# Start-up reordering in a three-stage software pipeline: input and weight load order, placement of two weight splits, and TensorE warm-up matmuls

A Trainium2 kernel in raw Bass, reviewed for correctness before it was run.

## The reference

~~~python
import numpy as np
import jax
import jax.numpy as jnp
def _softmax(x, axis=-1):
    return jax.nn.softmax(x, axis=axis)
def _gelu(x):
    return jax.nn.gelu(x, approximate=True)
def _silu(x):
    return jax.nn.silu(x)
def _sigmoid(x):
    return jax.nn.sigmoid(x)
def _layernorm(x, axis=-1, eps=1e-05):
    m = jnp.mean(x, axis=axis, keepdims=True)
    v = jnp.var(x, axis=axis, keepdims=True)
    return (x - m) / jnp.sqrt(v + eps)
def _scatter_add(tgt, idx, src, axis=0):
    return tgt.at[idx].add(src)
def _segment_sum(src, seg, n):
    return jax.ops.segment_sum(src, seg, n)
kernel_name = 'mk_macaron_d1_jaxref_r4_d825e9'
def setup_inputs(seed: int=0):
    np.random.seed(seed)
    _w = jnp.asarray
    def _L0_attn_setup():
        import jax, jax.numpy as jnp
        import numpy as np
        NUM_HEADS = 8
        CHUNK = 64
        def _retention(q, k, v):
            B, Hn, L, DK = q.shape
            DV = v.shape[-1]
            C = CHUNK
            N = L // C
            dt = q.dtype
            gamma = (1.0 - jnp.exp2(-5.0 - jnp.arange(Hn, dtype=jnp.float32))).astype(dt)
            q = q * DK ** (-0.5)
            idx = jnp.arange(C)
            diff = idx[:, None] - idx[None, :]
            D = jnp.where(diff >= 0, gamma[:, None, None] ** diff, 0.0).astype(dt)
            decay_q = (gamma[:, None] ** (idx[None, :] + 1)).astype(dt)
            decay_k = (gamma[:, None] ** (C - 1 - idx[None, :])).astype(dt)
            decay_s = (gamma ** C).astype(dt)
            def to_chunks(x):
                return jnp.moveaxis(x.reshape(B, Hn, N, C, -1), 2, 0)
            qs, ks, vs = map(to_chunks, (q, k, v))
            def step(S, x):
                qc, kc, vc = x
                attn = jnp.einsum('bhid,bhjd->bhij', qc, kc) * D
                o_intra = jnp.einsum('bhij,bhje->bhie', attn, vc)
                o_inter = jnp.einsum('bhid,bhde->bhie', qc * decay_q[None, :, :, None], S)
                S_new = decay_s[None, :, None, None] * S + jnp.einsum('bhjd,bhje->bhde', kc * decay_k[None, :, :, None], vc)
                return (S_new, o_intra + o_inter)
            S0 = jnp.zeros((B, Hn, DK, DV), dt)
            _, o = jax.lax.scan(step, S0, (qs, ks, vs))
            return jnp.moveaxis(o, 0, 2).reshape(B, Hn, L, DV)
        def _xavier(key, fan_in, fan_out, gain=2 ** (-2.5)):
            limit = gain * np.sqrt(6.0 / (fan_in + fan_out))
            return jax.random.uniform(key, (fan_in, fan_out), jnp.float32, -limit, limit)
        key = jax.random.key(seed)
        k0, k1, k2, k3, k4 = jax.random.split(key, 5)
        B, L, D = (2, 1024, 256)
        return {'hidden_states': jax.random.normal(k0, (B, L, D), jnp.float32), 'rel_pos': jnp.zeros((1,), jnp.float32), 'Wq': _xavier(k1, D, D), 'Wk': _xavier(k2, D, D), 'Wv': _xavier(k3, D, D), 'Wo': _xavier(k4, D, D)}
    _L0_attn_in = _L0_attn_setup()
    def _L0_ffn_setup():
        import jax, jax.numpy as jnp
        import numpy as np
        DIM = 256
        def _reference_tuple_inner(x, W_r, W_k, W_v, mu_r, mu_k):
            B, T, C = x.shape
            x_prev = jnp.concatenate([jnp.zeros((B, 1, C), x.dtype), x[:, :-1, :]], axis=1)
            xr = mu_r * x + (1.0 - mu_r) * x_prev
            xk = mu_k * x + (1.0 - mu_k) * x_prev
            r = jax.nn.sigmoid(jnp.einsum('btc,dc->btd', xr, W_r))
            k = jnp.einsum('btc,dc->btd', xk, W_k)
            k_act = jnp.square(jax.nn.relu(k))
            out = r * jnp.einsum('btc,dc->btd', k_act, W_v)
            new_state = x[:, -1, :]
            return (out, new_state)
        key = jax.random.key(seed)
        ks = jax.random.split(key, 6)
        B, T, C = (8, 512, DIM)
        x = jax.random.normal(ks[0], (B, T, C), dtype=jnp.float32)
        s = 1.0 / np.sqrt(C)
        W_r = jax.random.uniform(ks[1], (C, C), jnp.float32, -s, s)
        W_k = jax.random.uniform(ks[2], (C, C), jnp.float32, -s, s)
        W_v = jax.random.uniform(ks[3], (C, C), jnp.float32, -s, s)
        mu_r = jax.random.uniform(ks[4], (C,), jnp.float32)
        mu_k = jax.random.uniform(ks[5], (C,), jnp.float32)
        return {'x': x, 'W_r': W_r, 'W_k': W_k, 'W_v': W_v, 'mu_r': mu_r, 'mu_k': mu_k}
    _L0_ffn_in = _L0_ffn_setup()
    _d = {'L0_attn_hidden_states': _L0_attn_in['hidden_states'], 'L0_attn_rel_pos': _L0_attn_in['rel_pos'], 'L0_attn_Wq': _L0_attn_in['Wq'], 'L0_attn_Wk': _L0_attn_in['Wk'], 'L0_attn_Wv': _L0_attn_in['Wv'], 'L0_attn_Wo': _L0_attn_in['Wo'], 'L0_ffn_W_r': _L0_ffn_in['W_r'], 'L0_ffn_W_k': _L0_ffn_in['W_k'], 'L0_ffn_W_v': _L0_ffn_in['W_v'], 'L0_ffn_mu_r': _L0_ffn_in['mu_r'], 'L0_ffn_mu_k': _L0_ffn_in['mu_k']}
    _x0 = _d['L0_attn_hidden_states']
    _d['L0_attn_hidden_states'] = jax.random.normal(jax.random.fold_in(jax.random.key(seed), 1), (1, 4096, 256), dtype=_x0.dtype)
    del _x0
    return _d
def reference(L0_attn_hidden_states, L0_attn_rel_pos, L0_attn_Wq, L0_attn_Wk, L0_attn_Wv, L0_attn_Wo, L0_ffn_W_r, L0_ffn_W_k, L0_ffn_W_v, L0_ffn_mu_r, L0_ffn_mu_k):
    def _L0_attn_ref(hidden_states, rel_pos, Wq, Wk, Wv, Wo):
        import jax, jax.numpy as jnp
        import numpy as np
        NUM_HEADS = 8
        CHUNK = 64
        def _retention(q, k, v):
            B, Hn, L, DK = q.shape
            DV = v.shape[-1]
            C = CHUNK
            N = L // C
            dt = q.dtype
            gamma = (1.0 - jnp.exp2(-5.0 - jnp.arange(Hn, dtype=jnp.float32))).astype(dt)
            q = q * DK ** (-0.5)
            idx = jnp.arange(C)
            diff = idx[:, None] - idx[None, :]
            D = jnp.where(diff >= 0, gamma[:, None, None] ** diff, 0.0).astype(dt)
            decay_q = (gamma[:, None] ** (idx[None, :] + 1)).astype(dt)
            decay_k = (gamma[:, None] ** (C - 1 - idx[None, :])).astype(dt)
            decay_s = (gamma ** C).astype(dt)
            def to_chunks(x):
                return jnp.moveaxis(x.reshape(B, Hn, N, C, -1), 2, 0)
            qs, ks, vs = map(to_chunks, (q, k, v))
            def step(S, x):
                qc, kc, vc = x
                attn = jnp.einsum('bhid,bhjd->bhij', qc, kc) * D
                o_intra = jnp.einsum('bhij,bhje->bhie', attn, vc)
                o_inter = jnp.einsum('bhid,bhde->bhie', qc * decay_q[None, :, :, None], S)
                S_new = decay_s[None, :, None, None] * S + jnp.einsum('bhjd,bhje->bhde', kc * decay_k[None, :, :, None], vc)
                return (S_new, o_intra + o_inter)
            S0 = jnp.zeros((B, Hn, DK, DV), dt)
            _, o = jax.lax.scan(step, S0, (qs, ks, vs))
            return jnp.moveaxis(o, 0, 2).reshape(B, Hn, L, DV)
        def _xavier(key, fan_in, fan_out, gain=2 ** (-2.5)):
            limit = gain * np.sqrt(6.0 / (fan_in + fan_out))
            return jax.random.uniform(key, (fan_in, fan_out), jnp.float32, -limit, limit)
        B, L, Dm = hidden_states.shape
        Hd = Dm // NUM_HEADS
        q = (hidden_states @ Wq).reshape(B, L, NUM_HEADS, Hd).transpose(0, 2, 1, 3)
        k = (hidden_states @ Wk).reshape(B, L, NUM_HEADS, Hd).transpose(0, 2, 1, 3)
        v = (hidden_states @ Wv).reshape(B, L, NUM_HEADS, Hd).transpose(0, 2, 1, 3)
        o = _retention(q, k, v)
        o = o.transpose(0, 2, 1, 3).reshape(B, L, Dm)
        return o @ Wo
    def _L0_ffn_ref(x, W_r, W_k, W_v, mu_r, mu_k):
        import jax, jax.numpy as jnp
        import numpy as np
        DIM = 256
        def _reference_tuple_inner(x, W_r, W_k, W_v, mu_r, mu_k):
            B, T, C = x.shape
            x_prev = jnp.concatenate([jnp.zeros((B, 1, C), x.dtype), x[:, :-1, :]], axis=1)
            xr = mu_r * x + (1.0 - mu_r) * x_prev
            xk = mu_k * x + (1.0 - mu_k) * x_prev
            r = jax.nn.sigmoid(jnp.einsum('btc,dc->btd', xr, W_r))
            k = jnp.einsum('btc,dc->btd', xk, W_k)
            k_act = jnp.square(jax.nn.relu(k))
            out = r * jnp.einsum('btc,dc->btd', k_act, W_v)
            new_state = x[:, -1, :]
            return (out, new_state)
        return _reference_tuple_inner(x, W_r, W_k, W_v, mu_r, mu_k)[0]
    x = L0_attn_hidden_states
    x = x + 0.5 * _L0_ffn_ref(_layernorm(x, axis=-1), L0_ffn_W_r, L0_ffn_W_k, L0_ffn_W_v, L0_ffn_mu_r, L0_ffn_mu_k)
    x = x + _L0_attn_ref(_layernorm(x, axis=-1), L0_attn_rel_pos, L0_attn_Wq, L0_attn_Wk, L0_attn_Wv, L0_attn_Wo)
    x = x + 0.5 * _L0_ffn_ref(_layernorm(x, axis=-1), L0_ffn_W_r, L0_ffn_W_k, L0_ffn_W_v, L0_ffn_mu_r, L0_ffn_mu_k)
    return x
_drawn_inputs = setup_inputs
def setup_inputs(seed=0):
    import zlib
    import numpy as np
    out = dict(_drawn_inputs(seed))
    spreads = {}
    factors = {'L0_ffn_W_r': 3.173, 'L0_ffn_mu_r': 6.381}
    for name, (base, spread) in spreads.items():
        noise = np.random.default_rng([zlib.crc32(name.encode()), seed]).standard_normal(out[name].shape)
        drawn = base * np.exp(spread * noise) if base else spread * noise
        out[name] = jnp.asarray(drawn.astype(out[name].dtype))
    for name, factor in factors.items():
        out[name] = (out[name] * factor).astype(out[name].dtype)
    return out
~~~

## The kernel before

This version passed the check below.

~~~python
from contextlib import ExitStack
import numpy as np
import concourse.bass as bass
from concourse import mybir
F32 = mybir.dt.float32
F32R = mybir.dt.float32r
ALU = mybir.AluOpType
ACT = mybir.ActivationFunctionType
P = 128
D = 256
G = D // P
TILES = 2
BT = TILES * P
HEADS = 8
HD = D // HEADS
HG = P // HD
EPS = 1e-5
FFN1, RET, FFN2 = 0, 1, 2
def build(nc, x_in, weights, mu_in, ident_in, decay_in, decq_in, deck_in, gstate_in, mask_in, x_out):
    tokens = x_in.shape[0]
    NB = tokens // BT
    x_blocks = x_in.rearrange("(n t p) c -> n p t c", t=TILES, p=P)
    out_blocks = x_out.rearrange("(n t p) c -> n p t c", t=TILES, p=P)
    with ExitStack() as ctx:
        def sb(name, shape, dt=F32):
            return ctx.enter_context(nc.sbuf_tensor(name, [P] + shape, dt))
        def ring(name, count, shape, dt=F32):
            return [sb(f"{name}_{k}", shape, dt) for k in range(count)]
        def sem(name):
            return ctx.enter_context(nc.semaphore(name))
        def sem3(name):
            return [sem(f"{name}_{s}") for s in ("ffn1", "ret", "ffn2")]
        W_R, W_K, W_V, W_Q, W_KEY, W_VAL, W_O = range(7)
        w_f32 = [sb(f"w_f32_{w}", [G, D]) for w in range(7)]
        w_hi = [sb(f"w_hi_{w}", [G, D], F32R) for w in range(7)]
        w_lo = [sb(f"w_lo_{w}", [G, D], F32R) for w in range(7)]
        mu = sb("mu", [2, G])
        ident = sb("ident", [P])
        decay = sb("decay", [HG, G, P])
        decq = sb("decq", [G, BT])
        deck = sb("deck", [BT // P, D])
        gstate = sb("gstate", [G, HD])
        mask = sb("mask", [G, HG, HD])
        exponent = sb("exponent", [TILES])
        eps = sb("eps", [TILES])
        minus_one = sb("minus_one", [TILES])
        x0 = ring("x0", 4, [TILES, D])
        x1 = ring("x1", 2, [TILES, D])
        x2 = ring("x2", 2, [TILES, D])
        y = ring("y", 2, [TILES, D])
        stats = [ring(f"stats_{s}", 2, [TILES, 6]) for s in range(3)]
        moments = [ring(f"moments_{s}", 2, [TILES, 2]) for s in range(3)]
        var_eps = [ring(f"var_eps_{s}", 2, [TILES]) for s in range(3)]
        minus_mean = [ring(f"minus_mean_{s}", 2, [TILES]) for s in range(3)]
        rstd = [ring(f"rstd_{s}", 2, [TILES]) for s in range(3)]
        shift = [ring(f"shift_{s}", 2, [TILES]) for s in range(3)]
        xn = [ring(f"xn_{s}", 2, [TILES, D]) for s in range(3)]
        def ffn(name, count, shape, dt=F32):
            return {f: ring(f"{name}_{f}", count, shape, dt) for f in (FFN1, FFN2)}
        xnT = ffn("xnT", 2, [G, BT + 1])
        dT = ffn("dT", 2, [G, BT])
        xkT, xrT = ffn("xkT", 2, [G, BT]), ffn("xrT", 2, [G, BT])
        xk_hi, xk_lo = ffn("xk_hi", 2, [G, BT], F32R), ffn("xk_lo", 2, [G, BT], F32R)
        xr_hi, xr_lo = ffn("xr_hi", 2, [G, BT], F32R), ffn("xr_lo", 2, [G, BT], F32R)
        reluT, sqT = ffn("reluT", 1, [G, BT]), ffn("sqT", 1, [G, BT])
        ka_hi, ka_lo = ffn("ka_hi", 1, [G, BT], F32R), ffn("ka_lo", 1, [G, BT], F32R)
        rgate, gatedx = ffn("rgate", 1, [TILES, D]), ffn("gatedx", 1, [TILES, D])
        xa_hi, xa_lo = sb("xa_hi", [G, BT], F32R), sb("xa_lo", [G, BT], F32R)
        qT, kT = sb("qT", [G, BT]), sb("kT", [G, BT])
        vrow, krow = sb("vrow", [TILES, D]), sb("krow", [TILES, D])
        attn = [sb(f"attn_{r}", [G, TILES, P]) for r in range(HG)]
        state = [sb(f"state_{c}", [G, HD]) for c in range(TILES)]
        state_dec = [sb(f"state_dec_{c}", [G, HD]) for c in range(TILES)]
        state_bd = [sb(f"state_bd_{c}", [G, HG, HD]) for c in range(TILES)]
        o_hi, o_lo = sb("o_hi", [G, BT], F32R), sb("o_lo", [G, BT], F32R)
        bank = [ctx.enter_context(nc.psum_tensor(f"bank{b}", [P, 512], F32)) for b in range(8)]
        def halves(b):
            return bank[b][:].rearrange("p (g t) -> p g t", g=2)
        B_T = {FFN1: 2, RET: 3, FFN2: 5}
        B_HID, B_GATE, B_OUT = {FFN1: 3, FFN2: 5}, {FFN1: 6, FFN2: 6}, {FFN1: 0, FFN2: 5}
        B_Q, B_KEY, B_VAL, B_KROW = 7, 3, 0, 3
        B_SCORES = (1, 7, 4, 2)
        B_OT, B_U, B_Y = 2, (0, 7), 2
        w_loaded = [sem(f"w_loaded{w}") for w in range(7)]
        ident_loaded, mu_loaded = sem("ident_loaded"), sem("mu_loaded")
        tables_loaded = sem("tables_loaded")
        w_hi_ready = [sem(f"w_hi_ready{w}") for w in range(7)]
        w_lo_ready = [sem(f"w_lo_ready{w}") for w in range(7)]
        halo_zeroed, state_zeroed = sem("halo_zeroed"), sem("state_zeroed")
        constants_set = sem("constants_set")
        x0_loaded = [sem(f"x0_loaded{k}") for k in range(len(x0))]
        y_stored = [sem(f"y_stored{k}") for k in range(len(y))]
        stats_ready, moments_ready = sem3("stats_ready"), sem3("moments_ready")
        var_ready, minus_mean_ready = sem3("var_ready"), sem3("minus_mean_ready")
        rstd_ready, shift_ready = sem3("rstd_ready"), sem3("shift_ready")
        xn_ready = sem3("xn_ready")
        xnT_psum = sem3("xnT_psum")
        halo_ready, xnT_ready = sem3("halo_ready"), sem3("xnT_ready")
        d_ready = sem3("d_ready")
        xk_ready, xr_ready = sem3("xk_ready"), sem3("xr_ready")
        xk_hi_ready, xr_hi_ready = sem3("xk_hi_ready"), sem3("xr_hi_ready")
        xk_lo_ready, xr_lo_ready = sem3("xk_lo_ready"), sem3("xr_lo_ready")
        hid_psum, gate_psum, out_psum = sem3("hid_psum"), sem3("gate_psum"), sem3("out_psum")
        relu_ready, gate_ready = sem3("relu_ready"), sem3("gate_ready")
        sq_ready = sem3("sq_ready")
        ka_hi_ready, ka_lo_ready = sem3("ka_hi_ready"), sem3("ka_lo_ready")
        gated = sem3("gated")
        xout_ready = sem3("xout_ready")
        xa_hi_ready, xa_lo_ready = sem("xa_hi_ready"), sem("xa_lo_ready")
        q_psum, key_psum, val_psum, krow_psum = sem("q_psum"), sem("key_psum"), sem("val_psum"), sem("krow_psum")
        q_ready, key_ready, val_ready, krow_ready = sem("q_ready"), sem("key_ready"), sem("val_ready"), sem("krow_ready")
        scores_psum = sem("scores_psum")
        attn_ready = [sem(f"attn_ready{r}") for r in range(HG)]
        inter_done = [sem(f"inter_done{c}") for c in range(TILES)]
        intra_done = sem("intra_done")
        u_psum = [sem(f"u_psum{c}") for c in range(TILES)]
        state_scaled = [sem(f"state_scaled{c}") for c in range(TILES)]
        state_ready = [sem(f"state_ready{c}") for c in range(TILES)]
        state_bd_ready = [sem(f"state_bd_ready{c}") for c in range(TILES)]
        o_hi_ready, o_lo_ready = sem("o_hi_ready"), sem("o_lo_ready")
        y_psum = sem("y_psum")
        def outside(n):
            return not 0 <= n < NB
        def split(engine, w):
            engine.wait_ge(w_loaded[w], 16)
            engine.tensor_copy(w_hi[w][:], w_f32[w][:]).then_inc(w_hi_ready[w], 1)
            engine.wait_ge(w_hi_ready[w], 1)
            engine.tensor_tensor(w_lo[w][:], w_f32[w][:], w_hi[w][:].bitcast(F32), ALU.subtract).then_inc(w_lo_ready[w], 1)
        block = ctx.enter_context(nc.Block())
        @block.sync
        def _(sp):
            def load_x(n):
                if outside(n):
                    return
                sp.wait_ge(xout_ready[FFN1], max(n - len(x0) + 1, 0))
                sp.dma_start(x0[n % len(x0)][:], x_blocks[n]).then_inc(x0_loaded[n % len(x0)], 16)
            def load_w(w):
                sp.dma_start(w_f32[w][:], weights[w].rearrange("(g p) d -> p g d", g=G)).then_inc(w_loaded[w], 16)
            def store_y(n):
                if outside(n):
                    return
                sp.wait_ge(xout_ready[FFN2], n + 1)
                sp.dma_start(out_blocks[n], y[n % 2][:]).then_inc(y_stored[n % 2], 16)
            load_x(0)
            load_w(W_K)
            load_w(W_R)
            load_w(W_V)
            load_x(1)
            for w in (W_Q, W_KEY, W_VAL, W_O):
                load_w(w)
            for table, source in ((decq, decq_in), (deck, deck_in), (gstate, gstate_in), (mask, mask_in), (decay, decay_in)):
                sp.dma_start(table[:], source).then_inc(tables_loaded, 16)
            for n in range(2, len(x0)):
                load_x(n)
            for n in range(NB + 4):
                load_x(n + len(x0))
                store_y(n - 4)
            for k in range(len(y)):
                sp.wait_ge(y_stored[k], 16 * NB // 2)
        @block.gpsimd
        def _(pool):
            def inverse_std(s, n):
                if outside(n):
                    return
                m = moments[s][n % 2]
                pool.wait_ge(moments_ready[s], 2 * n + 2)
                pool.tensor_tensor(var_eps[s][n % 2][:], m[:, :, 1], eps[:], ALU.add).then_inc(var_ready[s], 1)
                pool.tensor_tensor(minus_mean[s][n % 2][:], m[:, :, 0], minus_one[:], ALU.mult).then_inc(minus_mean_ready[s], 1)
                pool.wait_ge(xn_ready[s], max(2 * (n - 1), 0))
                pool.wait_ge(var_ready[s], n + 1)
                pool.tensor_tensor(rstd[s][n % 2][:], var_eps[s][n % 2][:], exponent[:], ALU.pow).then_inc(rstd_ready[s], 1)
                pool.wait_ge(rstd_ready[s], n + 1)
                pool.wait_ge(minus_mean_ready[s], n + 1)
                pool.tensor_tensor(shift[s][n % 2][:], minus_mean[s][n % 2][:], rstd[s][n % 2][:], ALU.mult).then_inc(shift_ready[s], 1)
            def xr_low(f, n):
                if outside(n):
                    return
                pool.wait_ge(xr_hi_ready[f], n + 1)
                pool.tensor_tensor(xr_lo[f][n % 2][:], xrT[f][n % 2][:], xr_hi[f][n % 2][:].bitcast(F32),
                                   ALU.subtract).then_inc(xr_lo_ready[f], 1)
            def spread_state(c, n):
                if outside(n):
                    return
                pool.wait_ge(state_ready[c], n + 1)
                pool.wait_ge(inter_done[1 - c], n + c)
                pool.tensor_tensor(state_bd[1 - c][:], state[c][:].unsqueeze(2).broadcast_to([P, G, HG, HD]),
                                   mask[:], ALU.mult).then_inc(state_bd_ready[1 - c], 1)
            def add_ffn2(n):
                if outside(n):
                    return
                pool.wait_ge(gated[FFN2], n + 1)
                pool.wait_ge(y_stored[n % 2], 16 * (n // 2))
                pool.tensor_tensor(y[n % 2][:], x2[n % 2][:], gatedx[FFN2][0][:], ALU.add).then_inc(xout_ready[FFN2], 1)
            pool.memset(exponent[:], -0.5).then_inc(constants_set, 1)
            pool.memset(eps[:], EPS).then_inc(constants_set, 1)
            pool.memset(minus_one[:], -1.0).then_inc(constants_set, 1)
            for f in (FFN1, FFN2):
                pool.memset(xnT[f][0][:, :, 0:1], 0.0).then_inc(halo_zeroed, 1)
            pool.memset(state[1][:], 0.0).then_inc(state_zeroed, 1)
            pool.memset(state_bd[0][:], 0.0).then_inc(state_zeroed, 1)
            pool.wait_ge(constants_set, 3)
            def one_round(i):
                inverse_std(FFN1, i)
                if i == 0:
                    split(pool, W_V)
                    split(pool, W_Q)
                    split(pool, W_KEY)
                add_ffn2(i - 6)
                xr_low(FFN2, i - 5)
                inverse_std(FFN2, i - 4)
                spread_state(1, i - 4)
                xr_low(FFN1, i - 1)
                inverse_std(RET, i - 2)
                spread_state(0, i - 3)
            for i in range(NB + 6):
                one_round(i)
        @block.scalar
        def _(act):
            def normalize(s, n, x):
                if outside(n):
                    return
                act.wait_ge(shift_ready[s], n + 1)
                act.wait_ge(xnT_psum[s], max(n - 1, 0))
                for t in range(TILES):
                    act.activation(xn[s][n % 2][:, t, :], x[n % len(x)][:, t, :], ACT.Identity, bias=shift[s][n % 2][:, t:t + 1],
                                   scale=rstd[s][n % 2][:, t:t + 1]).then_inc(xn_ready[s], 1)
            def evacuate_T(f, n):
                if outside(n):
                    return
                act.wait_ge(xnT_psum[f], n + 1)
                act.wait_ge(xk_ready[f], max(2 * (n - 1), 0))
                act.wait_ge(xr_ready[f], max(2 * (n - 1), 0))
                act.activation(xnT[f][n % 2][:, :, 1:BT + 1], halves(B_T[f]), ACT.Copy).then_inc(xnT_ready[f], 1)
                if n > 0:
                    act.wait_ge(xnT_ready[f], n)
                    act.activation(xnT[f][n % 2][:, :, 0:1], xnT[f][(n - 1) % 2][:, :, BT:BT + 1], ACT.Copy).then_inc(halo_ready[f], 1)
            def xk_high(f, n):
                if outside(n):
                    return
                act.wait_ge(xk_ready[f], 2 * n + 2)
                act.wait_ge(hid_psum[f], max(n - 1, 0))
                act.activation(xk_hi[f][n % 2][:], xkT[f][n % 2][:], ACT.Copy).then_inc(xk_hi_ready[f], 1)
            def xr_high(f, n):
                if outside(n):
                    return
                act.wait_ge(xr_ready[f], 2 * n + 2)
                act.wait_ge(gate_psum[f], max(n - 1, 0))
                act.activation(xr_hi[f][n % 2][:], xrT[f][n % 2][:], ACT.Copy).then_inc(xr_hi_ready[f], 1)
            def relu(f, n):
                if outside(n):
                    return
                act.wait_ge(hid_psum[f], n + 1)
                act.activation(reluT[f][0][:], halves(B_HID[f]), ACT.Relu).then_inc(relu_ready[f], 1)
            def square(f, n):
                if outside(n):
                    return
                act.wait_ge(relu_ready[f], n + 1)
                act.wait_ge(ka_lo_ready[f], n)
                act.activation(sqT[f][0][:], reluT[f][0][:], ACT.Square).then_inc(sq_ready[f], 1)
            def square_high(f, n):
                if outside(n):
                    return
                act.wait_ge(relu_ready[f], n + 1)
                act.wait_ge(out_psum[f], n)
                act.activation(ka_hi[f][0][:], reluT[f][0][:], ACT.Square).then_inc(ka_hi_ready[f], 1)
            def sigmoid(f, n):
                if outside(n):
                    return
                act.wait_ge(gate_psum[f], n + 1)
                act.wait_ge(gated[f], n)
                act.activation(rgate[f][0][:], halves(B_GATE[f]), ACT.Sigmoid).then_inc(gate_ready[f], 1)
            def xa_high(n):
                if outside(n):
                    return
                act.wait_ge(xnT_psum[RET], n + 1)
                act.wait_ge(val_psum, n)
                act.activation(xa_hi[:], halves(B_T[RET]), ACT.Copy).then_inc(xa_hi_ready, 1)
            def evacuate_key(n):
                if outside(n):
                    return
                act.wait_ge(key_psum, n + 1)
                act.wait_ge(scores_psum, HG * n)
                act.activation(kT[:], halves(B_KEY), ACT.Copy).then_inc(key_ready, 1)
            def evacuate_value(n):
                if outside(n):
                    return
                act.wait_ge(val_psum, n + 1)
                act.wait_ge(u_psum[1], n)
                act.activation(vrow[:], halves(B_VAL), ACT.Copy).then_inc(val_ready, 1)
            def o_high(n):
                if outside(n):
                    return
                act.wait_ge(inter_done[1], n + 1)
                act.wait_ge(y_psum, n)
                act.activation(o_hi[:], halves(B_OT), ACT.Copy).then_inc(o_hi_ready, 1)
            act.dma_start(ident[:], ident_in).then_inc(ident_loaded, 16)
            act.dma_start(mu[:], mu_in).then_inc(mu_loaded, 16)
            act.preload_act_table(ACT.Sigmoid)
            def one_round(i):
                normalize(FFN1, i, x0)
                xk_high(FFN1, i - 1)
                sigmoid(FFN1, i - 2)
                xr_high(FFN2, i - 5)
                relu(FFN2, i - 5)
                square_high(FFN2, i - 5)
                evacuate_key(i - 3)
                evacuate_T(FFN1, i)
                square(FFN2, i - 5)
                normalize(FFN2, i - 4, x2)
                xr_high(FFN1, i - 1)
                evacuate_T(FFN2, i - 4)
                evacuate_value(i - 3)
                sigmoid(FFN2, i - 5)
                relu(FFN1, i - 1)
                xk_high(FFN2, i - 4)
                square_high(FFN1, i - 1)
                square(FFN1, i - 1)
                normalize(RET, i - 2, x1)
                o_high(i - 3)
                xa_high(i - 2)
            for i in range(NB + 5):
                one_round(i)
        @block.vector
        def _(dve):
            def layer_stats(s, n, x):
                if outside(n):
                    return
                if s == FFN1:
                    dve.wait_ge(x0_loaded[n % len(x0)], 16 * (n // len(x0) + 1))
                else:
                    dve.wait_ge(xout_ready[s - 1], n + 1)
                for t in range(TILES):
                    dve.bn_stats(stats[s][n % 2][:, t, :], x[n % len(x)][:, t, :]).then_inc(stats_ready[s], 1)
                dve.wait_ge(shift_ready[s], max(n - 1, 0))
                dve.wait_ge(stats_ready[s], 2 * n + 2)
                for t in range(TILES):
                    dve.bn_aggr(moments[s][n % 2][:, t, :], stats[s][n % 2][:, t, :]).then_inc(moments_ready[s], 1)
            def difference(f, n):
                if outside(n):
                    return
                if n == 0:
                    dve.wait_ge(halo_zeroed, 2)
                dve.wait_ge(xnT_ready[f], n + 1)
                dve.wait_ge(halo_ready[f], n)
                dve.tensor_tensor(dT[f][n % 2][:], xnT[f][n % 2][:, :, 1:BT + 1], xnT[f][n % 2][:, :, 0:BT],
                                  ALU.subtract).then_inc(d_ready[f], 1)
            def mix_k(f, n):
                if outside(n):
                    return
                if n == 0:
                    dve.wait_ge(mu_loaded, 16)
                dve.wait_ge(d_ready[f], n + 1)
                dve.wait_ge(xk_lo_ready[f], max(n - 1, 0))
                for g in range(G):
                    dve.scalar_tensor_tensor(out=xkT[f][n % 2][:, g, :], in0=dT[f][n % 2][:, g, :], scalar=mu[:, 1, g:g + 1],
                                             in1=xnT[f][n % 2][:, g, 0:BT], op0=ALU.mult, op1=ALU.add).then_inc(xk_ready[f], 1)
            def mix_r(f, n):
                if outside(n):
                    return
                dve.wait_ge(d_ready[f], n + 1)
                dve.wait_ge(xr_lo_ready[f], max(n - 1, 0))
                for g in range(G):
                    dve.scalar_tensor_tensor(out=xrT[f][n % 2][:, g, :], in0=dT[f][n % 2][:, g, :], scalar=mu[:, 0, g:g + 1],
                                             in1=xnT[f][n % 2][:, g, 0:BT], op0=ALU.mult, op1=ALU.add).then_inc(xr_ready[f], 1)
            def xk_low(f, n):
                if outside(n):
                    return
                dve.wait_ge(xk_hi_ready[f], n + 1)
                dve.tensor_tensor(xk_lo[f][n % 2][:], xkT[f][n % 2][:], xk_hi[f][n % 2][:].bitcast(F32),
                                  ALU.subtract).then_inc(xk_lo_ready[f], 1)
            def square_low(f, n):
                if outside(n):
                    return
                dve.wait_ge(sq_ready[f], n + 1)
                dve.wait_ge(ka_hi_ready[f], n + 1)
                dve.tensor_tensor(ka_lo[f][0][:], sqT[f][0][:], ka_hi[f][0][:].bitcast(F32), ALU.subtract).then_inc(ka_lo_ready[f], 1)
            def gate(f, n):
                if outside(n):
                    return
                dve.wait_ge(out_psum[f], n + 1)
                dve.wait_ge(gate_ready[f], n + 1)
                if f == FFN2:
                    dve.wait_ge(xout_ready[FFN2], n)
                dve.scalar_tensor_tensor(out=gatedx[f][0][:], in0=halves(B_OUT[f]), scalar=0.5, in1=rgate[f][0][:],
                                         op0=ALU.mult, op1=ALU.mult).then_inc(gated[f], 1)
            def add_ffn1(n):
                if outside(n):
                    return
                dve.wait_ge(gated[FFN1], n + 1)
                dve.tensor_tensor(x1[n % 2][:], x0[n % len(x0)][:], gatedx[FFN1][0][:], ALU.add).then_inc(xout_ready[FFN1], 1)
            def xa_low(n):
                if outside(n):
                    return
                dve.wait_ge(xa_hi_ready, n + 1)
                dve.tensor_tensor(xa_lo[:], halves(B_T[RET]), xa_hi[:].bitcast(F32), ALU.subtract).then_inc(xa_lo_ready, 1)
            def decayed_query(n):
                if outside(n):
                    return
                if n == 0:
                    dve.wait_ge(tables_loaded, 16 * 5)
                dve.wait_ge(q_psum, n + 1)
                dve.wait_ge(inter_done[1], n)
                dve.tensor_tensor(qT[:], halves(B_Q), decq[:], ALU.mult).then_inc(q_ready, 1)
            def decayed_key(n):
                if outside(n):
                    return
                dve.wait_ge(krow_psum, n + 1)
                dve.wait_ge(u_psum[1], n)
                dve.tensor_tensor(krow[:], halves(B_KROW), deck[:], ALU.mult).then_inc(krow_ready, 1)
            def mask_scores(r, n):
                if outside(n):
                    return
                dve.wait_ge(scores_psum, HG * n + r + 1)
                dve.wait_ge(intra_done, n)
                dve.tensor_tensor(attn[r][:], bank[B_SCORES[r]][:].rearrange("p (g c i) -> p g c i", g=G, c=TILES),
                                  decay[:, r, :, :].unsqueeze(2).broadcast_to([P, G, TILES, P]), ALU.mult).then_inc(attn_ready[r], 1)
            def scale_state(c, n):
                if outside(n):
                    return
                if n == 0 and c == 0:
                    dve.wait_ge(state_zeroed, 2)
                dve.wait_ge(state_ready[1 - c], n + c)
                dve.tensor_tensor(state_dec[c][:], state[1 - c][:], gstate[:], ALU.mult).then_inc(state_scaled[c], 1)
            def update_state(c, n):
                if outside(n):
                    return
                dve.wait_ge(u_psum[c], n + 1)
                dve.wait_ge(state_scaled[c], n + 1)
                dve.wait_ge(state_bd_ready[1 - c], n)
                dve.tensor_tensor(state[c][:], bank[B_U[c]][:, 0:G * HD].rearrange("p (g e) -> p g e", g=G), state_dec[c][:],
                                  ALU.add).then_inc(state_ready[c], 1)
            def o_low(n):
                if outside(n):
                    return
                dve.wait_ge(o_hi_ready, n + 1)
                dve.tensor_tensor(o_lo[:], halves(B_OT), o_hi[:].bitcast(F32), ALU.subtract).then_inc(o_lo_ready, 1)
            def add_retention(n):
                if outside(n):
                    return
                dve.wait_ge(y_psum, n + 1)
                dve.wait_ge(xout_ready[FFN2], max(n - 1, 0))
                dve.tensor_tensor(x2[n % 2][:], halves(B_Y), x1[n % 2][:], ALU.add).then_inc(xout_ready[RET], 1)
            def one_round(i):
                layer_stats(FFN1, i, x0)
                if i == 0:
                    split(dve, W_K)
                    split(dve, W_R)
                gate(FFN2, i - 6)
                xk_low(FFN2, i - 5)
                difference(FFN1, i - 1)
                scale_state(1, i - 4)
                square_low(FFN1, i - 2)
                mix_k(FFN1, i - 1)
                o_low(i - 4)
                update_state(1, i - 4)
                scale_state(0, i - 3)
                mix_r(FFN1, i - 1)
                xa_low(i - 3)
                mix_r(FFN2, i - 5)
                xk_low(FFN1, i - 1)
                if i == 1:
                    split(dve, W_VAL)
                    split(dve, W_O)
                add_retention(i - 4)
                gate(FFN1, i - 2)
                layer_stats(FFN2, i - 4, x2)
                add_ffn1(i - 2)
                decayed_query(i - 3)
                layer_stats(RET, i - 2, x1)
                decayed_key(i - 3)
                square_low(FFN2, i - 5)
                mask_scores(3, i - 3)
                mask_scores(0, i - 3)
                mask_scores(2, i - 3)
                difference(FFN2, i - 4)
                mask_scores(1, i - 3)
                mix_k(FFN2, i - 4)
                update_state(0, i - 3)
            for i in range(NB + 6):
                one_round(i)
        @block.tensor
        def _(pe):
            def freed(n, *holders):
                if outside(n):
                    return
                for read, m in holders:
                    if not outside(m):
                        pe.wait_ge(read, m + 1)
                        return
            def transpose_T(s, n):
                if outside(n):
                    return
                if s == FFN1 and n == 0:
                    pe.wait_ge(ident_loaded, 16)
                pe.wait_ge(xn_ready[s], 2 * n + 2)
                for g in range(G):
                    for t in range(TILES):
                        mm = pe.transpose(halves(B_T[s])[:, g, t * P:(t + 1) * P], xn[s][n % 2][:, t, g * P:(g + 1) * P], ident[:])
                mm.then_inc(xnT_psum[s], 1)
            def half_T(b, w, hi, lo, m):
                cols = slice(m * P, (m + 1) * P)
                passes = [(w_hi[w], hi), (w_lo[w], hi), (w_hi[w], lo)]
                for j, (g, (wt, xt)) in enumerate([(g, p) for g in range(G) for p in passes]):
                    mm = pe.matmul(halves(b)[:, m, :], wt[:, g, cols], xt[:, g, :], start=(j == 0), stop=(j == 5))
                return mm
            def half_rows(b, w, hi, lo, t):
                cols = slice(t * P, (t + 1) * P)
                passes = [(hi, w_hi[w]), (hi, w_lo[w]), (lo, w_hi[w])]
                for j, (g, (xt, wt)) in enumerate([(g, p) for g in range(G) for p in passes]):
                    mm = pe.matmul(halves(b)[:, t, :], xt[:, g, cols], wt[:, g, :], start=(j == 0), stop=(j == 5))
                return mm
            def weight_split(n, w):
                if n == 0:
                    pe.wait_ge(w_hi_ready[w], 1)
                    pe.wait_ge(w_lo_ready[w], 1)
            def hidden(f, n, half):
                if outside(n):
                    return
                if half == 0:
                    pe.wait_ge(xk_lo_ready[f], n + 1)
                    weight_split(n, W_K)
                mm = half_T(B_HID[f], W_K, xk_hi[f][n % 2], xk_lo[f][n % 2], half)
                if half == 1:
                    mm.then_inc(hid_psum[f], 1)
            def gate(f, n, half):
                if outside(n):
                    return
                if half == 0:
                    pe.wait_ge(xr_lo_ready[f], n + 1)
                    weight_split(n, W_R)
                mm = half_rows(B_GATE[f], W_R, xr_hi[f][n % 2], xr_lo[f][n % 2], half)
                if half == 1:
                    mm.then_inc(gate_psum[f], 1)
            def ffn_out(f, n, half):
                if outside(n):
                    return
                if half == 0:
                    pe.wait_ge(ka_lo_ready[f], n + 1)
                    weight_split(n, W_V)
                mm = half_rows(B_OUT[f], W_V, ka_hi[f][0], ka_lo[f][0], half)
                if half == 1:
                    mm.then_inc(out_psum[f], 1)
            def query(n, half):
                if outside(n):
                    return
                if half == 0:
                    pe.wait_ge(xa_lo_ready, n + 1)
                    weight_split(n, W_Q)
                mm = half_T(B_Q, W_Q, xa_hi, xa_lo, half)
                if half == 1:
                    mm.then_inc(q_psum, 1)
            def key(n, half):
                if outside(n):
                    return
                if half == 0:
                    pe.wait_ge(xa_lo_ready, n + 1)
                    weight_split(n, W_KEY)
                mm = half_T(B_KEY, W_KEY, xa_hi, xa_lo, half)
                if half == 1:
                    mm.then_inc(key_psum, 1)
            def value(n, half):
                if outside(n):
                    return
                if half == 0:
                    pe.wait_ge(xa_lo_ready, n + 1)
                    weight_split(n, W_VAL)
                mm = half_rows(B_VAL, W_VAL, xa_hi, xa_lo, half)
                if half == 1:
                    mm.then_inc(val_psum, 1)
            def key_rows(n):
                if outside(n):
                    return
                pe.wait_ge(key_ready, n + 1)
                for c in range(TILES):
                    for g in range(G):
                        mm = pe.transpose(halves(B_KROW)[:, c, g * P:(g + 1) * P], kT[:, g, c * P:(c + 1) * P], ident[:])
                mm.then_inc(krow_psum, 1)
            def scores(n, group, last):
                if outside(n):
                    return
                g, c = group // TILES, group % TILES
                pe.wait_ge(q_ready, n + 1)
                pe.wait_ge(key_ready, n + 1)
                for r in range(HG):
                    rows = slice(r * HD, (r + 1) * HD)
                    mm = pe.matmul(bank[B_SCORES[r]][:, group * P:(group + 1) * P], kT[rows, g, c * P:(c + 1) * P],
                                   qT[rows, g, c * P:(c + 1) * P], start=True, stop=True)
                    if last:
                        mm.then_inc(scores_psum, 1)
            def inter(c, n):
                if outside(n):
                    return
                if c == 0:
                    pe.wait_ge(q_ready, n + 1)
                    pe.wait_ge(state_bd_ready[0], n)
                    if n == 0:
                        pe.wait_ge(state_zeroed, 2)
                else:
                    pe.wait_ge(state_bd_ready[1], n + 1)
                for g in range(G):
                    mm = pe.matmul(halves(B_OT)[:, g, c * P:(c + 1) * P], state_bd[c][:, g, :, :].rearrange("p h e -> p (h e)"),
                                   qT[:, g, c * P:(c + 1) * P], start=(c == 0 and g == 0), stop=(c == 1),
                                   skip_group_check=True)
                mm.then_inc(inter_done[c], 1)
            def intra(n):
                if outside(n):
                    return
                pe.wait_ge(val_ready, n + 1)
                for c in range(TILES):
                    for g in range(G):
                        for r in range(HG):
                            if c == 0 and g == 0:
                                pe.wait_ge(attn_ready[r], n + 1)
                            cols = slice(g * P + r * HD, g * P + (r + 1) * HD)
                            mm = pe.matmul(halves(B_OT)[r * HD:(r + 1) * HD, g, c * P:(c + 1) * P], vrow[:, c, cols],
                                           attn[r][:, g, c, :], start=False, stop=(c == 0), skip_group_check=True)
                mm.then_inc(intra_done, 1)
            def outer(c, n):
                if outside(n):
                    return
                pe.wait_ge(krow_ready, n + 1)
                pe.wait_ge(val_ready, n + 1)
                for g in range(G):
                    for r in range(HG):
                        cols = slice(g * P + r * HD, g * P + (r + 1) * HD)
                        mm = pe.matmul(bank[B_U[c]][r * HD:(r + 1) * HD, g * HD:(g + 1) * HD], krow[:, c, cols],
                                       vrow[:, c, cols], start=True, stop=True, skip_group_check=True)
                mm.then_inc(u_psum[c], 1)
            def retention_out(n, half):
                if outside(n):
                    return
                if half == 0:
                    pe.wait_ge(o_lo_ready, n + 1)
                    weight_split(n, W_O)
                mm = half_rows(B_Y, W_O, o_hi, o_lo, half)
                if half == 1:
                    mm.then_inc(y_psum, 1)
            def keep_warm(b, count):
                for _ in range(count):
                    pe.matmul(bank[b][:, 0:D], w_hi[W_K][:, 0, 0:P], w_hi[W_K][:, 0, :], start=True, stop=True)
            def one_round(i):
                freed(i, (xout_ready[RET], i - 4), (o_lo_ready, i - 4), (attn_ready[3], i - 4), (xnT_ready[FFN1], i - 1))
                transpose_T(FFN1, i)
                query(i - 3, 1)
                freed(i - 5, (gate_ready[FFN1], i - 2), (gate_ready[FFN2], i - 6))
                gate(FFN2, i - 5, 0)
                freed(i - 3, (gated[FFN1], i - 2), (state_ready[0], i - 4), (val_ready, i - 4))
                value(i - 3, 0)
                freed(i - 3, (key_ready, i - 3), (xa_lo_ready, i - 3), (relu_ready[FFN1], i - 2), (krow_ready, i - 4))
                key_rows(i - 3)
                freed(i - 3, (attn_ready[0], i - 4))
                freed(i - 3, (q_ready, i - 3), (state_ready[1], i - 4), (attn_ready[1], i - 4))
                freed(i - 3, (attn_ready[2], i - 4))
                freed(i - 3, (xnT_ready[FFN1], i), (xout_ready[RET], i - 4), (o_lo_ready, i - 4), (attn_ready[3], i - 4))
                scores(i - 3, 0, False)
                scores(i - 3, 1, False)
                scores(i - 3, 3, False)
                scores(i - 3, 2, True)
                freed(i - 4, (relu_ready[FFN2], i - 5), (gated[FFN2], i - 6), (xnT_ready[FFN2], i - 5))
                transpose_T(FFN2, i - 4)
                value(i - 3, 1)
                gate(FFN2, i - 5, 1)
                freed(i - 1, (krow_ready, i - 3), (key_ready, i - 3), (xa_lo_ready, i - 3), (relu_ready[FFN1], i - 2))
                hidden(FFN1, i - 1, 0)
                freed(i - 3, (attn_ready[3], i - 3), (xnT_ready[FFN1], i), (xout_ready[RET], i - 4), (o_lo_ready, i - 4))
                inter(0, i - 3)
                freed(i - 5, (xnT_ready[FFN2], i - 4), (relu_ready[FFN2], i - 5), (gated[FFN2], i - 6))
                ffn_out(FFN2, i - 5, 0)
                freed(i - 3, (val_ready, i - 3), (gated[FFN1], i - 2), (state_ready[0], i - 4))
                outer(0, i - 3)
                hidden(FFN1, i - 1, 1)
                ffn_out(FFN2, i - 5, 1)
                freed(i - 1, (gate_ready[FFN2], i - 5), (gate_ready[FFN1], i - 2))
                gate(FFN1, i - 1, 0)
                intra(i - 3)
                freed(i - 3, (attn_ready[1], i - 3), (q_ready, i - 3), (state_ready[1], i - 4))
                outer(1, i - 3)
                inter(1, i - 3)
                gate(FFN1, i - 1, 1)
                freed(i - 4, (gated[FFN2], i - 5), (xnT_ready[FFN2], i - 4), (relu_ready[FFN2], i - 5))
                hidden(FFN2, i - 4, 0)
                freed(i - 2, (relu_ready[FFN1], i - 1), (krow_ready, i - 3), (key_ready, i - 3), (xa_lo_ready, i - 3))
                transpose_T(RET, i - 2)
                hidden(FFN2, i - 4, 1)
                freed(i - 1, (state_ready[0], i - 3), (val_ready, i - 3), (gated[FFN1], i - 2))
                ffn_out(FFN1, i - 1, 0)
                freed(i - 3, (o_lo_ready, i - 3), (attn_ready[3], i - 3), (xnT_ready[FFN1], i), (xout_ready[RET], i - 4))
                retention_out(i - 3, 0)
                ffn_out(FFN1, i - 1, 1)
                retention_out(i - 3, 1)
                freed(i - 2, (xa_lo_ready, i - 2), (relu_ready[FFN1], i - 1), (krow_ready, i - 3), (key_ready, i - 3))
                key(i - 2, 0)
                freed(i - 2, (state_ready[1], i - 3), (attn_ready[1], i - 3), (q_ready, i - 3))
                query(i - 2, 0)
                key(i - 2, 1)
            for i in range(NB + 5):
                one_round(i)
def tables():
    gamma = (1.0 - 2.0 ** (-5.0 - np.arange(HEADS))).astype(np.float64)
    head = np.arange(HEADS).reshape(G, HG)
    i = np.arange(P)
    diff = i[None, :] - i[:, None]
    lower = (diff >= 0) * gamma[:, None, None] ** (P - 1 - i)[:, None]
    decay = np.stack([np.stack([lower[head[g, r]] for g in range(G)], 1) for r in range(HG)], 1)
    by_partition = np.repeat(head.T, HD, 0)
    decq = np.tile(gamma[by_partition][:, :, None] ** (i + 1 - P), (1, 1, TILES)) * HD ** -0.5
    by_column = np.repeat(np.arange(HEADS), HD)
    deck = np.repeat((gamma[by_column][None, :] ** (P - 1 - i)[:, None])[:, None, :], TILES, 1)
    gstate = np.repeat((gamma[by_partition] ** P)[:, :, None], HD, 2)
    own = (np.arange(P)[:, None, None] // HD == np.arange(HG)[None, :, None]) * np.ones((1, 1, HD))
    mask = own[:, None, :, :] * gstate[:, :, None, :]
    return [np.ascontiguousarray(t, dtype=np.float32) for t in (np.eye(P), decay, decq, deck, gstate, mask)]
def kernel(L0_attn_hidden_states, L0_attn_rel_pos, L0_attn_Wq, L0_attn_Wk, L0_attn_Wv, L0_attn_Wo,
           L0_ffn_W_r, L0_ffn_W_k, L0_ffn_W_v, L0_ffn_mu_r, L0_ffn_mu_k):
    import concourse.bacc as bacc
    from concourse.bass_utils import run_bass_kernel_spmd
    shape = L0_attn_hidden_states.shape
    x = np.ascontiguousarray(L0_attn_hidden_states).reshape(-1, D)
    weights = [np.ascontiguousarray(w) for w in (np.asarray(L0_ffn_W_r).T, np.asarray(L0_ffn_W_k).T, np.asarray(L0_ffn_W_v).T,
                                                 L0_attn_Wq, L0_attn_Wk, L0_attn_Wv, L0_attn_Wo)]
    mu = np.stack([np.asarray(L0_ffn_mu_r).reshape(G, P), np.asarray(L0_ffn_mu_k).reshape(G, P)])
    mu = np.ascontiguousarray(mu.transpose(2, 0, 1))
    arrays = {"x": x, "mu": mu}
    arrays.update({f"w{n}": w for n, w in enumerate(weights)})
    arrays.update(dict(zip(("ident", "decay", "decq", "deck", "gstate", "mask"), tables())))
    nc = bacc.Bacc("TRN2", target_bir_lowering=False, num_devices=1)
    aps = {n: nc.dram_tensor(f"in_{n}", a.shape, mybir.dt.from_np(a.dtype), kind="ExternalInput").ap() for n, a in arrays.items()}
    out = nc.dram_tensor("x_out", x.shape, F32, kind="ExternalOutput").ap()
    build(nc, aps["x"], [aps[f"w{n}"] for n in range(7)], aps["mu"], aps["ident"], aps["decay"], aps["decq"],
          aps["deck"], aps["gstate"], aps["mask"], out)
    r = run_bass_kernel_spmd(nc, [{f"in_{n}": a for n, a in arrays.items()}], core_ids=[0])
    return np.asarray(r.results[0]["x_out"]).reshape(shape)
~~~

## The change

The change shortens the pipeline's fill. The first four activation blocks are loaded between the FFN weights, so early LayerNorm rounds do not wait behind attention weights and tables. The Pool splits of `W_Q` and `W_KEY` move to round 1, because nothing needs them before round 2. Throwaway matmuls keep TensorE busy in rounds 0 and 1, in a bank not yet in use, and the first read of `gstate` gains its own wait on the table loads.

~~~diff
--- before.py
+++ after.py
@@ -142,17 +142,17 @@
                 sp.wait_ge(xout_ready[FFN2], n + 1)
                 sp.dma_start(out_blocks[n], y[n % 2][:]).then_inc(y_stored[n % 2], 16)
             load_x(0)
             load_w(W_K)
+            load_x(1)
             load_w(W_R)
+            load_x(2)
             load_w(W_V)
-            load_x(1)
+            load_x(3)
             for w in (W_Q, W_KEY, W_VAL, W_O):
                 load_w(w)
             for table, source in ((decq, decq_in), (deck, deck_in), (gstate, gstate_in), (mask, mask_in), (decay, decay_in)):
                 sp.dma_start(table[:], source).then_inc(tables_loaded, 16)
-            for n in range(2, len(x0)):
-                load_x(n)
             for n in range(NB + 4):
                 load_x(n + len(x0))
                 store_y(n - 4)
             for k in range(len(y)):
@@ -202,15 +202,16 @@
             def one_round(i):
                 inverse_std(FFN1, i)
                 if i == 0:
                     split(pool, W_V)
-                    split(pool, W_Q)
-                    split(pool, W_KEY)
                 add_ffn2(i - 6)
                 xr_low(FFN2, i - 5)
                 inverse_std(FFN2, i - 4)
                 spread_state(1, i - 4)
                 xr_low(FFN1, i - 1)
+                if i == 1:
+                    split(pool, W_Q)
+                    split(pool, W_KEY)
                 inverse_std(RET, i - 2)
                 spread_state(0, i - 3)
             for i in range(NB + 6):
                 one_round(i)
@@ -418,8 +419,9 @@
                 if outside(n):
                     return
                 if n == 0 and c == 0:
                     dve.wait_ge(state_zeroed, 2)
+                    dve.wait_ge(tables_loaded, 16 * 5)
                 dve.wait_ge(state_ready[1 - c], n + c)
                 dve.tensor_tensor(state_dec[c][:], state[1 - c][:], gstate[:], ALU.mult).then_inc(state_scaled[c], 1)
             def update_state(c, n):
                 if outside(n):
@@ -640,8 +642,13 @@
                     pe.matmul(bank[b][:, 0:D], w_hi[W_K][:, 0, 0:P], w_hi[W_K][:, 0, :], start=True, stop=True)
             def one_round(i):
                 freed(i, (xout_ready[RET], i - 4), (o_lo_ready, i - 4), (attn_ready[3], i - 4), (xnT_ready[FFN1], i - 1))
                 transpose_T(FFN1, i)
+                if i == 0:
+                    pe.wait_ge(w_hi_ready[W_K], 1)
+                    keep_warm(B_Q, 8)
+                if i == 1:
+                    keep_warm(B_Q, 10)
                 query(i - 3, 1)
                 freed(i - 5, (gate_ready[FFN1], i - 2), (gate_ready[FFN2], i - 6))
                 gate(FFN2, i - 5, 0)
                 freed(i - 3, (gated[FFN1], i - 2), (state_ready[0], i - 4), (val_ready, i - 4))
~~~

## The check

The check is the build for the chip, then a run in the instruction-level simulator with its race detector on. The run must end, and the outputs must be finite and agree with the reference within bounds. The ways it can end:

A. it passes
B. a data race: two accesses to the same memory (SBUF, PSUM or DRAM) that nothing orders, a PSUM bank conflict among them
C. a semaphore race: a wait that different increments can meet, or an increment or clear that is not ordered with a wait and can change what the wait sees
D. deadlock or hang: instructions wait on each other for ever, whether the build finds the cycle, the simulator stops, or the run times out
E. NaN or inf turns up in an output or on the way
F. wrong values: finite, but they differ from the reference by more than the check allows
G. a read of memory that was never written or still holds another tile's data, or an access out of bounds
H. the build refuses the kernel: no space, an operand or instruction that the hardware rules do not allow, or a check of the builder such as low-precision accumulation
I. the chip stops the program with an error

## The review, before the run

**Load order on the sync queue.** `load_x(1)` to `load_x(3)` now come before the attention weights and tables. Their guard is `sp.wait_ge(xout_ready[FFN1], max(n - len(x0) + 1, 0))`, which is 0 for n ≤ 3, so nothing blocks. Each block has its own slot and semaphore. Every block is still loaded exactly once, since the steady loop starts at `load_x(4)`. Reuse of a slot is unchanged.

**Orderings the old queue order may have hidden.** Previously x blocks 2 and 3 were issued after the tables. DVE waited for block 2 in round 2, before `scale_state(0, 0)` read `gstate` in round 3. The first explicit `tables_loaded` wait came only later in that round, in `decayed_query`. With x moved ahead, that incidental order is gone, so each table reader needs a check:
- `gstate` is first read by `scale_state(0, 0)`, now behind `dve.wait_ge(tables_loaded, 16 * 5)`. Five loads of 16 give 80, so the wait means all five have landed.
- `decq`, `deck` and `decay` are read on DVE after that point.
- `mask` is read on Pool by `spread_state(0, 0)`. It waits for `state_ready[0]`, which DVE raises in `update_state` after the table wait.
- `mu` and `ident` travel on the ACT queue with their own waits.
- Each weight read follows `engine.wait_ge(w_loaded[w], 16)`.
- ACT's read of `x0` follows `shift_ready`, which follows `moments_ready`, which follows `x0_loaded`.

**Moved Pool splits.** `W_Q` and `W_KEY` are split in Pool round 1, after `xr_low(FFN1, 0)`. That waits for ACT's `xr_high(FFN1, 0)`, then DVE's `mix_r(FFN1, 0)`, then the evacuated transpose of block 0. None of these needs `W_Q` or `W_KEY`. The consumers are `key(0, 0)` and `query(0, 0)` in PE round 2, and both call `weight_split` at n = 0. Pool's `inverse_std(RET, 0)` comes in round 2, after the splits, with no wait back on `key(0, 0)` or `query(0, 0)`. There is no cycle.

**Warm-up matmuls.** `keep_warm(B_Q, 8)` and `keep_warm(B_Q, 10)` write columns 0–255 of bank 7.
- Operands: both come from `w_hi[W_K]`, fully written by the DVE copy. PE waits with `pe.wait_ge(w_hi_ready[W_K], 1)`. That semaphore has one increment and never falls, so the round 1 call is covered.
- Progress: DVE raises it in round 0 after `layer_stats(FFN1, 0)`, which needs only DMAs and DVE's own semaphores. PE cannot be stuck there.
- Bank sharing: bank 7 also serves query, `B_SCORES[1]` and `B_U[1]`. Its first real writer is `query(0, 0)` in round 2, and its first reader is `decayed_query(0)` after `q_psum`. No other engine touches it in rounds 0 and 1.
- Write order: the later PE writes follow on the same in-order engine. The Trainium skill's TensorE page says matmuls start and finish in program order.
- Written bits: each warm-up matmul has `start=True, stop=True`. The first query matmul of each half starts its group again and overwrites, so no warm-up value is accumulated. The PSUM page of the Trainium skill describes this clearing of a whole bank.
- Legality: 128 × 128 stationary, 128 × 256 moving and F32R on both sides match shapes `half_rows` already uses. The output stays in one bank.

**Added DVE wait.** The table DMAs are issued before any blocking wait on SP, so it always clears.

**Numerics.** No arithmetic that reaches an output has changed.

The place that deserves least trust is the set of table reads that lost their queue-order cover. The only unguarded one, `gstate`, received a wait. The second is bank 7, whose lifetime starts after the last warm-up matmul.

Chances: A 94%, B 2.5%, C 0.5%, D 1%, E 0.3%, F 0.5%, G 0.5%, H 0.5%, I 0.2%.

Forecast: A

## The result

The version passed the check. It also gave the right result on a Trainium2 chip.

## An earlier try

An earlier version of this change failed with a data race:

~~~text
RaceCondition: Single-core race (core 0)
READ(gstate) without proper synchronization with prior op WRITE(gstate) that updates tables_loaded to 48, but this READ only waited on tables_loaded >= 0. The prior op is SDMA packets on HWDGE queue of SP (qSPDynamicHW) engines 0,1,2,3,4,5,6,7,8,9,10,11,12,13,14,15 (#13 on engine 0).
Prior Instruction I-69 :  SP DMACopy out=[dt.float32@gstate_set:[[64, 128], [1, 64]]] in=[dt.float32@in_gstate_set:[[64, 128], [1, 64]]] queue=qSPDynamicHW mode=Copy oob_is_err=True cce_op=AluOpType.bypass single_packet=False ant_dge_precooked=True  update:S[tables_loaded]+=16
Current Instruction I-2014 : DVE TensorTensor wait:S[state_ready1]>=0 out=[dt.float32@state_dec_0_set:[[64, 128], [1, 64]]] in=[dt.float32@state_1_set:[[64, 128], [1, 64]], dt.float32@gstate_set:[[64, 128], [1, 64]]] op=AluOpType.mult  update:S[state_scaled0]++1
~~~

From that version to this one:

~~~diff
--- before.py
+++ after.py
@@ -420,6 +420,7 @@
                     return
                 if n == 0 and c == 0:
                     dve.wait_ge(state_zeroed, 2)
+                    dve.wait_ge(tables_loaded, 16 * 5)
                 dve.wait_ge(state_ready[1 - c], n + c)
                 dve.tensor_tensor(state_dec[c][:], state[1 - c][:], gstate[:], ALU.mult).then_inc(state_scaled[c], 1)
             def update_state(c, n):
~~~

## Which parts matter

Each of these was run through the same check:

- the change without its part at lines 146 to 148 (from `load_w(W_R)`) of the kernel before: deadlocked ("DeadlockException: Deadlock detected! / simulate(): machine quiescent with 9 timeline(s) still parked — deadlock: /   core 0 I-169: parked on SemWait { wait: SyncWait { sync_type: semaphore, id: 136, ant_name: Some("moments_ready_ffn1"), wait_mode: sem_ge_imm, wait_value: Some(6), wait_reg: None }, receive_overhead_ns: 35 }")
- the change without its part at lines 422 to 422 (from `dve.wait_ge(state_ready[1 - c], n + c)`) of the kernel before: failed with a data race ("RaceCondition: Single-core race (core 0) / READ(gstate) without proper synchronization with prior op WRITE(gstate) that updates tables_loaded to 48, but this READ only waited on tables_loaded >= 0. The prior op is SDMA packets on HWDGE queue of SP (qSPDynamicHW) engines 0,1,2,3,4,5,6,7,8,9,10,11,12,13,14,15 (#13 on engine 0). / Prior Instruction I-69 :  SP DMACopy out=[dt.float32@gstate_set:[[64, 128], [1, 64]]] in=[dt.float32@in_gstate_set:[[64, 128], [1, 64]]] queue=qSPDynamicHW mode=Copy oob_is_err=True cce_op=AluOpType.bypass single_packet=False ant_")
- the change without its part at lines 644 to 644 (from `query(i - 3, 1)`) of the kernel before: passed the check

## Why

**The `gstate` read.** This is the place that decides the case. In the kernel before, SP issued `load_x(2)` and `load_x(3)` after the five tables. In DVE's code, `layer_stats(FFN1, 2)` in round 2 waits for block 2, ahead of `scale_state(0, 0)` in round 3 (`scale_state(0, i - 3)` with i = 3). The change moves those x loads ahead of the tables, so that wait no longer says anything about `gstate`.

The wait in `decayed_query` comes later in the same round, after `scale_state(0, i - 3)`. The new line `dve.wait_ge(tables_loaded, 16 * 5)` inside `scale_state` replaces the lost cover.

The earlier try and the run without this part both failed with the race on `gstate`. The earlier try's report can be matched to the code. The reader writes `state_dec_0` and waits for `state_ready1` at 0, which is c = 0 and n = 0. The writer takes `tables_loaded` to 48, because `gstate` is the third of five loads of 16. The line is therefore necessary.

The number matters too. "DMA: Bandwidth & Descriptors" in the Trainium skill says that a count shared by DMAs in flight can be filled by parts of several. A wait of 48 would not name the third load, while 80 means all five. A wait of 48 here was not run.

**The other tables.** `decayed_query`, `decayed_key` and the `mask_scores` calls come after a table wait in DVE order. Pool's `spread_state(0, 0)` waits for `state_ready[0]`, which `update_state(0, 0)` raises at the end of DVE's round 3.

**Each block loaded once.** The loop over `range(2, len(x0))` is gone, and the steady loop starts at block 4. The inserted `load_x(2)` and `load_x(3)` are therefore the only loads of those blocks. The run without the part at lines 146 to 148 deadlocked on `moments_ready_ffn1` at 6. That is `2 * n + 2` with n = 2, so Pool was waiting for the statistics of block 2. This fits blocks 2 and 3 never being loaded.

**Bank 7.** In PE order both `keep_warm(B_Q, …)` calls, in rounds 0 and 1, come before `query(0, 0)`, the first useful writer, in round 2. DVE reads the bank first in `decayed_query(0)`, after `q_psum`. Each query half begins with `start=(j == 0)`, so nothing of the warm-up is added in.

Placed at `i == 3`, the calls would fall between the two halves of query 0 and overwrite columns 0 to 255, the finished half (not run). Without the warm-up the check also passes, so correctness does not depend on it.

**The moved splits.** Pool splits `W_Q` and `W_KEY` in round 1. PE first waits for them in round 2, in `key(0, 0)` and `query(0, 0)`. What Pool waits for just before, in `xr_low(FFN1, 0)`, needs neither weight.

The same lines under `i == 3` would deadlock (not run). PE's `key(0, 0)` in round 2 precedes its `transpose_T(FFN1, 3)` in round 3. ACT's `evacuate_T(FFN1, 3)` needs that transpose and precedes `xr_high(FFN1, 2)`. Pool's `xr_low(FFN1, 2)` needs `xr_high(FFN1, 2)` and precedes the splits. PE would wait for the splits, and Pool, through ACT, for PE.

**Not settled.** No run isolates the moved splits. That the kernel before passed because of its queue order is inferred from the code and from the race that appears without it. No timing is shown, so whether the fill became shorter is unknown.

## On a chip

The result states that this version also gave the right result on a Trainium2 chip, so the simulator pass is backed there. Whether the version without the new `gstate` wait would give wrong numbers on a chip was not run, and whether the warm-up matmuls save time is also open; nothing shown bears on either.

## The review in hindsight

The forecast was right. The deciding step was to ask what the old queue order had been hiding: "Previously x blocks 2 and 3 were issued after the tables." From there the review found that `scale_state(0, 0)` reads `gstate` before the wait in `decayed_query`, and that only the added line covers it. The earlier try and the run without that line confirm this exactly.

It then went through the other four tables instead of stopping at the one that had received a wait. That was needed to forecast a pass. It also checked that every block is still loaded once, which the deadlocked run shows to be a live risk.

One place is thinner than it could be. For bank 7 the review says that its "lifetime starts after the last warm-up matmul", and names `query(0, 0)` in round 2 as the first real writer, but does not say from which round a warm-up call would do harm. Query 0 is split over rounds 2 and 3, so a warm-up call two rounds later would land on a finished half. The same holds for the splits: it showed that there is no cycle in round 1, without finding the round at which one appears.

## What to carry to other kernels

When DMAs on one queue are reordered, list every reader that had no wait of its own on the moved or overtaken loads, because a wait on a later load may have been covering it; here the first reader of one table raced until it got its own wait. Put the wait before the first reader in the program order of each engine that reads the load, unless a semaphore chain already orders that reader after it, and when several loads in flight together share a semaphore wait for their full sum. When a load loop is replaced by single calls, check that every block is still loaded exactly once, since a missing load can show up as a deadlock at a consumer far from the queue, as it did here.
